# A change to a kernel

A Trainium2 kernel in Tile for eight cores. Each change is traced through the code before it is run; then its result is given, and at the end why.

## The inputs

From the reference program:

~~~python
kernel_name = 'mk_seq_preln_d1_jaxref_r8_2bed22'
~~~

The reference program's inputs, by name, type and shape, before any split over the cores:

~~~text
L0_attn_x: bfloat16 [2, 2048, 128]
L0_attn_in_proj_w: bfloat16 [128, 512]
L0_attn_conv_w: bfloat16 [256, 4]
L0_attn_conv_b: bfloat16 [256]
L0_attn_x_proj_w: bfloat16 [256, 40]
L0_attn_dt_proj_w: bfloat16 [8, 256]
L0_attn_dt_proj_b: bfloat16 [256]
L0_attn_A_log: bfloat16 [256, 16]
L0_attn_D: bfloat16 [256]
L0_attn_out_proj_w: bfloat16 [256, 128]
L0_attn_ln_g: bfloat16 [128]
L0_attn_ln_b: bfloat16 [128]
L0_ffn_centroids: bfloat16 [8, 128]
L0_ffn_gamma: bfloat16 [8, 128]
L0_ffn_beta: bfloat16 [8, 128]
L0_ffn_W1: bfloat16 [8, 512, 128]
L0_ffn_b1: bfloat16 [8, 512]
L0_ffn_W2: bfloat16 [8, 128, 512]
L0_ffn_b2: bfloat16 [8, 128]
~~~

## The kernel

This version passes the check below.

~~~python
from concourse import mybir
import concourse.bass as bass
F32 = mybir.dt.float32
BF = mybir.dt.bfloat16
U32 = mybir.dt.uint32
AF = mybir.ActivationFunctionType
OP = mybir.AluOpType
RG = [list(range(8))]
NCH = 4
TC = 512
TL = 64
PAD = 32
EPS = 1e-5
NEG = -1e30
DLY = 1
LOOK = 4
def input_shard_spec():
    return {
        "L0_attn_dt_proj_w": (None, "core_b"),
        "L0_attn_dt_proj_b": ("core_b",),
        "L0_attn_A_log": ("core_b", "hbm"),
        "L0_attn_D": ("core_b",),
    }
def kernel(tc, ins, outs):
    nc = tc.nc
    V, S, G, PE, SY = nc.vector, nc.scalar, nc.gpsimd, nc.tensor, nc.sync
    I = {k[3:]: v[tuple(slice(None) for _ in v.shape)] for k, v in ins.items()}
    out = outs[0][:, :, :]
    from contextlib import ExitStack
    with ExitStack() as st:
        P = st.enter_context(tc.sbuf_pool(name="const", bufs=1))
        W = st.enter_context(tc.sbuf_pool(name="work", bufs=2))
        DR = st.enter_context(tc.tile_pool(name="dr", bufs=1, space=bass.MemoryType.DRAM))
        PJ = st.enter_context(tc.psum_pool(name="pj", bufs=3))
        YP = st.enter_context(tc.psum_pool(name="yp", bufs=1))
        TR = st.enter_context(tc.psum_pool(name="tr", bufs=1))
        HP = st.enter_context(tc.psum_pool(name="hp", bufs=2))
        MO = st.enter_context(tc.psum_pool(name="mo", bufs=1))
        xb = P.tile([128, PAD + NCH * TC], BF, name="xb")
        w1t = P.tile([128, 8, 512], BF, name="w1t")
        w2t = P.tile([128, 8, 512], BF, name="w2t")
        mb = P.tile([128, 8, 512], BF, name="mb")
        ys = P.tile([128, NCH, 8, TL], BF, name="ys")
        yr = P.tile([128, NCH, 8, TL], BF, name="yr")
        fs_ = P.tile([128, NCH, 128], BF, name="fs_")
        fin = P.tile([128, NCH, 8, 128], BF, name="fin")
        st.enter_context(tc.manual_schedule())
        cc = st.enter_context(tc.collective(replica_groups=RG, shared_outs=[xb[:, PAD:], w1t[:], w2t[:], mb[0:32], yr[:], fin[:]], sems=3 * NCH + 2))
        SX, SW, SYR, SF, SW2 = cc.sems[0:NCH], cc.sems[NCH], cc.sems[NCH + 1:2 * NCH + 1], cc.sems[2 * NCH + 1:3 * NCH + 1], cc.sems[3 * NCH + 1]
        one = P.tile([128, 1], F32, name="one")
        G.memset(one[:], 1.0)
        idf = P.tile([128, 128], F32, name="idf")
        G.memset(idf[:], 1.0)
        G.affine_select(out=idf[:], in_=idf[:], compare_op=OP.is_equal, fill=0.0, base=0,
                        pattern=[[-1, 128]], channel_multiplier=1)
        nh = P.tile([128, 8], F32, name="nh")
        G.memset(nh[:], -0.5)
        iou = P.tile([128, 8], U32, name="iou")
        G.iota(iou[:], pattern=[[1, 8]], base=0, channel_multiplier=0)
        ohT = [P.tile([128, 128], BF, name=f"ohT{k}") for k in range(2)]
        pidg = G.partition_id()
        gb = (pidg >> 1) & 1
        go = 1 - gb
        rowa = P.tile([6, 128], BF, name="rowa")
        G.dma_start(out=rowa[2:4, :], in_=I["attn_conv_b"].rearrange("(b d) -> b d", b=2))
        G.dma_start(out=rowa[4:5, :], in_=I["attn_dt_proj_b"].unsqueeze(0))
        G.dma_start(out=rowa[5:6, :], in_=I["attn_D"].unsqueeze(0))
        x0 = P.tile([128, 2, 4, 128], BF, name="x0")
        xv0 = I["attn_x"].rearrange("b (c p k) d -> b c p k d", c=NCH, k=4)
        SY.dma_start(out=x0[:, 0], in_=xv0[0, 0])
        SY.dma_start(out=x0[:, 1], in_=xv0[1, 0])
        rows = P.tile([10, 128], BF, name="rows")
        alog = P.tile([128, 8], BF, name="alog")
        cwb = P.tile([128, 2, 512], BF, name="cwb")
        dtw = P.tile([8, 128], BF, name="dtw")
        ip = P.tile([128, 2, 2, 128], BF, name="ip")
        wx = P.tile([128, 2, 40], BF, name="wx")
        S.dma_start(out=rowa[0:1, :], in_=I["attn_ln_g"].unsqueeze(0))
        S.dma_start(out=cwb[:].rearrange("p b f -> p (b f)"),
                    in_=I["attn_conv_w"].rearrange("d k -> (d k)").unsqueeze(0).broadcast_to((128, 1024)))
        S.dma_start(out=alog[:], in_=I["attn_A_log"][:, :])
        S.dma_start(out=rowa[1:2, :], in_=I["attn_ln_b"].unsqueeze(0))
        S.activation(one[:], one[:], AF.Sqrt)
        SY.dma_start(out=ip[:].rearrange("p z b d -> p (z b d)"), in_=I["attn_in_proj_w"][:, :])
        SY.dma_start(out=wx[:], in_=I["attn_x_proj_w"].rearrange("(b d) c -> d b c", b=2))
        pid = SY.partition_id()
        xt = P.tile([128, NCH, 128], BF, name="xt")
        xv = I["attn_x"].rearrange("b (c r t) d -> b r t c d", c=NCH, r=8)
        SY.dma_start(out=xt[0:64, :, :], in_=xv[0, bass.ds(pid, 1)].squeeze(0))
        SY.dma_start(out=xt[64:128, :, :], in_=xv[1, bass.ds(pid, 1)].squeeze(0))
        SY.dma_start(out=dtw[:], in_=I["attn_dt_proj_w"][:, :])
        w1r = P.tile([128, 4, 128], BF, name="w1r")
        SY.dma_start(out=w1r[:], in_=I["ffn_W1"][bass.ds(pid, 1)].squeeze(0).rearrange("(k f) d -> f k d", k=4))
        w2r = P.tile([128, 512], BF, name="w2r")
        SY.dma_start(out=w2r[:], in_=I["ffn_W2"][bass.ds(pid, 1)].squeeze(0))
        SY.dma_start(out=rows[0:1, :], in_=I["ffn_gamma"][bass.ds(pid, 1), :])
        SY.dma_start(out=rows[1:2, :], in_=I["ffn_beta"][bass.ds(pid, 1), :])
        SY.dma_start(out=rows[2:10, :], in_=I["ffn_centroids"][:, :])
        b1t = P.tile([32, 512], BF, name="b1t")
        SY.dma_start(out=b1t[:], in_=I["ffn_b1"][bass.ds(pid, 1), :].broadcast_to((32, 512)))
        wo = P.tile([128, 2, 128], BF, name="wo")
        SY.dma_start(out=wo[:], in_=I["attn_out_proj_w"].rearrange("(b d) m -> d b m", b=2))
        b2 = P.tile([128, 128], BF, name="b2")
        wrm = P.tile([128, 512], BF, name="wrm")
        V.memset(wrm[:], 0.0)
        V.memset(b2[:], 0.0)
        SY.dma_start(out=b2[0:8, :], in_=I["ffn_b2"][:, :])
        idb = P.tile([128, 128], BF, name="idb")
        sel = P.tile([16, 8, 128], BF, name="sel")
        avg = P.tile([128, 128], F32, name="avg")
        V.memset(xb[:, 0:PAD], 0.0)
        V.memset(avg[:], 1.0 / 128)
        pidv = V.partition_id()
        va = (pidv >> 2) & 1
        vb = (pidv >> 1) & 1
        vo = 1 - vb
        vh = pidv & 1
        pids = S.partition_id()
        sb = (pids >> 1) & 1
        so = 1 - sb
        sh = pids & 1
        def warm(k):
            for _ in range(k):
                w = PJ.tile([128, 512], F32, name="wps", tag="pj")
                PE.matmul(w[:], wrm[:, 0:128], wrm[:], start=True, stop=True)
        def lnstat(src, name):
            st6 = P.tile([128, 4, 6], F32, name="st" + name)
            mv = P.tile([128, 4, 2], F32, name="mv" + name)
            for c in range(4):
                V.bn_stats(st6[:, c, :], src[:, c, :])
            for c in range(4):
                V.bn_aggr(mv[:, c, :], st6[:, c, :])
            rs = P.tile([128, 2, 4], F32, name="rs" + name)
            V.tensor_scalar(rs[:, 0, :], mv[:, :, 1], 1.0 + EPS, EPS * EPS, OP.mult, OP.add)
            V.tensor_scalar(rs[:, 1, :], mv[:, :, 1], EPS, None, OP.add)
            return mv, rs
        warm(16)
        pa = P.tile([128, 6], F32, name="pa")
        xh = P.tile([128, 4, 128], F32, name="xh")
        x0o = x0[:, bass.ds(va, 1)].squeeze(1)
        mv0, rs0 = lnstat(x0o, "a")
        rq0 = P.tile([128, 2, 4], F32, name="rq0")
        S.activation(rq0[:], rs0[:], AF.Sqrt)
        am = P.tile([128, 8], F32, name="am")
        S.activation(am[:], alog[:], AF.Exp)
        wk = P.tile([128, 2, 4, 128], BF, name="wk")
        for j, v in ((0, gb), (1, go)):
            G.tensor_tensor(wk[:, j, :, :], ip[:, 0, bass.ds(v, 1), :].broadcast_to((128, 4, 128)),
                            cwb[:, bass.ds(v, 1), :].squeeze(1).rearrange("p (d k) -> p k d", k=4), OP.mult)
        for t in ohT:
            G.memset(t[:], 0.0)
        G.memset(mb[64:128].rearrange("p e f -> p (e f)").bitcast(F32), 0.0)
        wxx = P.tile([128, 2, 24], BF, name="wxx")
        for s, v in ((0, sb), (1, so)):
            S.activation(wxx[:, s, 0:8], wx[:, bass.ds(v, 1), 0:8].squeeze(1), AF.Copy)
            S.activation(wxx[:, s, 8:24].rearrange("p (s n) -> p s n", s=2),
                         wx[:, bass.ds(v, 1), 8:40].squeeze(1).rearrange("p (s h n) -> p s h n", s=2, h=2)[:, :, bass.ds(sh, 1), :].squeeze(2), AF.Copy)
        V.tensor_copy(idb[:], idf[:])
        rr0 = P.tile([128, 2, 4], F32, name="rr0")
        V.reciprocal(rr0[:], rq0[:])
        tph = [PJ.tile([128, 2, 128], F32, name="tp", tag="pj") for _ in range(2)]
        for k in range(4):
            V.tensor_scalar(xh[:, k, :], x0o[:, k, :], mv0[:, k, 0:1], rr0[:, 0, k:k + 1], OP.subtract, OP.mult)
            if k == 2:
                pps0 = TR.tile([128, 6], BF, name="pps0", tag="tr")
                PE.transpose(pps0[:], rowa[:], idb[0:6, 0:6])
            PE.transpose(tph[k // 2][:, k % 2, :], xh[:, k, :], idf[:])
        V.tensor_copy(pa[:], pps0[:])
        LNG, LNB, DTB, DD = pa[:, 0:1], pa[:, 1:2], pa[:, 4:5], pa[:, 5:6]
        xb0 = xb[:, PAD:PAD + TC].rearrange("p (t k) -> p k t", k=4)
        for j in range(2):
            V.tensor_scalar(xb0[:, 2 * j:2 * j + 2, :], tph[j][:], LNG, LNB, OP.mult, OP.add)
        wdT = P.tile([8, 2, 128], BF, name="wdT")
        wdp = HP.tile([8, 2, 128], BF, name="wdp", tag="hp")
        for s in range(2):
            PE.transpose(wdp[:, s, :], wxx[:, s, 0:8], idb[:])
        S.activation(wdT[:], wdp[:], AF.Copy)
        wdq = HP.tile([128, 2, 128], F32, name="wdq", tag="hp")
        for s in range(2):
            PE.matmul(wdq[:, s, :], wdT[:, s, :], dtw[:], start=True, stop=True)
        S.activation(one[:], one[:], AF.Silu)
        CB = P.tile([128, 2], F32, name="cb")
        V.tensor_copy(CB[:, 0:1], pa[:, 2:4][:, bass.ds(vb, 1)])
        V.tensor_copy(CB[:, 1:2], pa[:, 2:4][:, bass.ds(vo, 1)])
        mv, rsb = lnstat(xt, "b")
        rr = P.tile([128, 2, 4], F32, name="rr")
        G.tensor_tensor(rr[:, 0, 1:4], rsb[:, 0, 1:4], nh[:, 0:3], OP.pow)
        G.memset(mb[32:64].rearrange("p e f -> p (e f)").bitcast(F32), 0.0)
        wd = P.tile([128, 2, 2, 128], BF, name="wd")
        V.tensor_copy(wd[:, 0], wdq[:])
        V.tensor_tensor(wd[:, 1], wdq[:], wd[:, 0], OP.subtract)
        wz = P.tile([128, 128], BF, name="wz")
        xs = P.tile([128, NCH, 2, 4, TL], BF, name="xs")
        tpx = MO.tile([128, 3, 128], F32, name="tpx", tag="mop")
        def xn_prep():
            for c in range(1, NCH):
                V.tensor_scalar(xh[:, c, :], xt[:, c, :], mv[:, c, 0:1], rr[:, 0, c:c + 1], OP.subtract, OP.mult)
                PE.transpose(tpx[:, c - 1, :], xh[:, c, :], idf[:])
        def xn_send(c):
            src = tpx[:, c - 1, :].rearrange("p (a t) -> p a t", a=2).unsqueeze(2).broadcast_to((128, 2, 4, TL))
            V.tensor_scalar(xs[:, c], src, LNG, LNB, OP.mult, OP.add)
            dst = xb[:, PAD + c * TC:PAD + (c + 1) * TC].rearrange("p (r t) -> p r t", r=8)
            inc = cc.remote_dma_broadcast_einops(dst, xs[:, c].rearrange("p a x t -> p (a x) t"), remote_sem=SX[c],
                                                 rearrange="R p S f -> S p R f")
            cc.wait_inc(SX[c], inc, acquire=[xb[:, PAD + c * TC:PAD + (c + 1) * TC]])
        ddg = P.tile([128, 128], BF, name="ddg")
        dh = P.tile([128, 1], F32, name="dh")
        ic = P.tile([32, 2], F32, name="ic")
        btb = P.tile([128, 32], BF, name="btb")
        cen = P.tile([128, 8], F32, name="cen")
        pc = P.tile([128, 10], F32, name="pc")
        GAM, BET, CEN = pc[:, 0:1], pc[:, 1:2], pc[:, 2:10]
        def diag():
            V.tensor_scalar(dh[:], DD, 0.5, None, OP.mult)
            V.tensor_scalar(ddg[:], idb[:], dh[:], None, OP.mult)
        def late_params():
            pps = TR.tile([128, 10], BF, name="pps", tag="tr")
            PE.transpose(pps[:], rows[:], idb[0:10, 0:10])
            V.tensor_copy(pc[:], pps[:])
            V.tensor_copy(btb[:], pc[:, 1:2].broadcast_to((128, 32)))
        def centroids():
            cm = TR.tile([128, 8], F32, name="cm", tag="tr")
            PE.matmul(cm[:], avg[:], CEN, start=True, stop=True)
            V.tensor_tensor(cen[:], CEN, cm[:], OP.subtract)
        uo = P.tile([128, NCH, TC], BF, name="uo")
        ux = P.tile([128, NCH, TC], BF, name="ux")
        zs = P.tile([128, NCH, TC], F32, name="zs")
        dbc = P.tile([16, NCH, TC], BF, name="dbc")
        de = P.tile([128, NCH, TC], F32, name="de")
        du = P.tile([128, NCH, TC], BF, name="du")
        xv1 = P.tile([128, NCH, 128], F32, name="xv1")
        def conv(c, s, pool=PJ, tag="pj"):
            dst = (uo, ux)[s]
            ps = pool.tile([128, TC], F32, name="ps" if tag == "pj" else tag, tag=tag)
            for k in range(4):
                o = PAD + c * TC - 3 + k
                PE.matmul(ps[:], wk[:, s, k, :], xb[:, o:o + TC], start=(k == 0), stop=(k == 3))
            S.activation(dst[:, c, :], ps[:], AF.Silu, bias=CB[:, s:s + 1])
        def zproj(c):
            ps = PJ.tile([128, TC], F32, name="ps", tag="pj")
            PE.matmul(ps[:], wz[:], xb[:, PAD + c * TC:PAD + (c + 1) * TC], start=True, stop=True)
            S.activation(zs[:, c, :], ps[:], AF.Silu)
        dps = {}
        def dtproj(c):
            ps = PJ.tile([128, TC], F32, name="psd", tag="pj")
            for i, (x, s, j) in enumerate(((uo, 0, 0), (uo, 0, 1), (ux, 1, 0), (ux, 1, 1))):
                PE.matmul(ps[:], wd[:, j, s, :], x[:, c, :], start=(i == 0), stop=(i == 3))
            dps[c] = ps
        xps = {}
        def xproj(c):
            ps = PJ.tile([16, TC], F32, name="psx", tag="pj")
            PE.matmul(ps[:], wxx[:, 0, 8:24], uo[:, c, :], start=True, stop=False)
            PE.matmul(ps[:], wxx[:, 1, 8:24], ux[:, c, :], start=False, stop=True)
            xps[c] = ps
            if c > 1:
                S.activation(dbc[:, c, :], ps[:], AF.Copy)
        def xcopy(c):
            V.tensor_copy(dbc[:, c, :], xps[c][:])
        def softplus(c):
            S.activation(de[:, c, :], dps[c][:], AF.Softplus, bias=DTB)
        def dumul(c):
            (V if c <= 1 else G).tensor_tensor(du[:, c, :], de[:, c, :], uo[:, c, :], OP.mult)
        bc = {}
        scr = {}
        def bstore(c):
            scr[c] = DR.tile([16, TC], BF, name=f"scr{c}")
            SY.dma_start(out=scr[c][:], in_=dbc[:, c, :])
        def bload(c, *parts, after=None):
            for s in parts:
                bc[c, s] = W.tile([128, 4, TC], BF, name=f"bc{s}")
                ld = SY.dma_start(out=bc[c, s][:], in_=scr[c][s * 4:s * 4 + 4, :].unsqueeze(0).broadcast_to((128, 4, TC)))
                if after is not None:
                    tc.add_manual_dep(ld.ins, after.ins.name, mybir.DependencyInfo(mybir.DependencyClass.Sync, mybir.DependencyReason.DATA),
                                      reason="keeps the DMA queues free for the exchange")
        das, hh, yps = {}, {}, {}
        def expo(c, n):
            da = W.tile([128, TC], F32, name="da", bufs=8)
            S.activation(da[:], de[:, c, :], AF.Exp, scale=am[:, n:n + 1])
            das[c, n] = da
        bps = {}
        def bsel(n):
            bps[n] = HP.tile([128, TC], F32, name="bp", tag="hp")
            PE.matmul(bps[n][:], sel[:, n, :], dbc[:, 0, :], start=True, stop=True)
        dbs = {}
        def dbu(c, n):
            db = W.tile([128, TC], BF, name="db", bufs=4)
            V.tensor_tensor(db[:], du[:, c, :], bps[n][:] if c == 0 and n < 4 else bc[c, n // 4][:, n % 4, :], OP.mult)
            dbs[c, n] = db
        def scan(c, n):
            h = W.tile([128, TC], BF, name="h", bufs=12)
            init = 0.0 if c == 0 else hh[c - 1, n][:, TC - 1:TC]
            si[c, n] = V.tensor_tensor_scan(h[:], das[c, n][:], dbs[c, n][:], init, OP.mult, OP.add)
            hh[c, n] = h
            if c > 0 or n > 1:
                qmul(c, n)
        def qmul(c, n):
            q = W.tile([128, TC], BF, name="q", bufs=8)
            (V if c == NCH - 1 and n == 7 else G).tensor_tensor(q[:], hh[c, n][:], bc[c, 2 + n // 4][:, n % 4, :], OP.mult)
            qs[c, n] = q
        qs, si = {}, {}
        def acc(i):
            c, n = i // 8, i % 8
            if n == 0:
                yps[c] = YP.tile([128, TC], F32, name="yp")
                PE.matmul(yps[c][:], ddg[:], uo[:, c, :], start=True, stop=False)
            PE.matmul(yps[c][:], idb[:], qs[c, n][:], start=False, stop=(n == 7))
        def yout(c):
            V.tensor_tensor(ys[:, c].rearrange("p s t -> p (s t)"), yps[c][:], zs[:, c, :], OP.mult)
            inc = cc.remote_dma_broadcast_einops(yr[:, c], ys[:, c], remote_sem=SYR[c], rearrange="R p S f -> S p R f")
            cc.wait_inc(SYR[c], inc, acquire=[yr[:, c]])
        m = {}
        def moe_steps(c):
            d = m[c] = {}
            t = lambda name, sh, dt=F32: d.setdefault(name, W.tile(sh, dt, name=name))
            tail = c == NCH - 1
            def po():
                d["po"] = TR.tile([128, 128], F32, name="po", tag="tr")
                for a in range(2):
                    for k in range(4):
                        PE.matmul(d["po"][a * 64:(a + 1) * 64, :], yr[:, c, 4 * a + k, :], wo[:, k // 2, :], start=(k == 0), stop=(k == 3))
            def x1():
                V.tensor_tensor(t("x1", [128, 128])[:], d["po"][:], xv1[:, c, :], OP.add)
                tp = TR.tile([128, 128], F32, name="tpf", tag="tr")
                PE.transpose(tp[:], d["x1"][:], idf[:])
                S.activation(t("xT", [128, 128])[:], tp[:], AF.Copy)
                if not tail:
                    score()
            def score():
                d["sc"] = TR.tile([128, 8], F32, name="sc", tag="tr")
                PE.matmul(d["sc"][:], d["xT"][:], cen[:], start=True, stop=True)
            def stats():
                V.bn_stats(t("s6", [128, 6])[:], d["x1"][:])
            def var():
                V.bn_aggr(t("m2", [128, 2])[:], d["s6"][:])
                r2, m2 = t("r2", [128, 2]), d["m2"]
                V.tensor_scalar(r2[:, 0:1], m2[:, 1:2], 1.0 + EPS, EPS * EPS, OP.mult, OP.add)
                V.tensor_scalar(r2[:, 1:2], m2[:, 1:2], EPS, None, OP.add)
                G.tensor_tensor(t("r3", [128, 2])[:], r2[:], nh[:, 0:2], OP.pow)
            def norm():
                x1, m2, r3 = d["x1"], d["m2"], d["r3"]
                V.tensor_scalar(t("fb", [128, 128], BF)[:], x1[:], m2[:, 0:1], r3[:, 0:1], OP.subtract, OP.mult)
                fbp = PJ.tile([128, 128], BF, name="fbp", tag="pj")
                PE.transpose(fbp[:], d["fb"][:], idb[:])
                S.activation(t("fbT", [128, 128], BF)[:], fbp[:], AF.Copy)
                t("hd", [128, 32, 128], BF)
            def resid():
                x1, m2, r3 = d["x1"], d["m2"], d["r3"]
                G.tensor_scalar(t("f", [128, 128])[:], x1[:], m2[:, 0:1], r3[:, 1:2], OP.subtract, OP.mult)
                G.tensor_tensor(x1[:], x1[:], d["f"][:], OP.add)
            def top():
                if tail:
                    d["scs"] = d["sc"]
                else:
                    V.tensor_copy(t("scs", [128, 8])[:], d["sc"][:])
                V.max(t("mx", [128, 8])[:], d["scs"][:])
            def gate():
                V.tensor_scalar(t("al", [128, 1])[:], d["mx"][:, 0:1], d["r3"][:, 1:2], None, OP.mult)
                S.activation(d["al"][:], d["al"][:], AF.Exp, scale=-1.0)
            def onehot():
                V.max_index(t("ix", [128, 8], U32)[:], d["mx"][:], d["scs"][:])
                V.tensor_tensor(t("oh", [128, 8], BF)[:], iou[:], d["ix"][:, 0:1].broadcast_to((128, 8)), OP.is_equal)
                ohp = PJ.tile([8, 128], BF, name="ohp", tag="pj")
                PE.transpose(ohp[:], d["oh"][:], idb[:])
                S.activation(ohT[c % 2][0:8, :], ohp[:], AF.Copy)
            def gate0():
                V.tensor_scalar(d["al"][:], d["al"][:], 1.0, None, OP.add)
            def gate1():
                V.reciprocal(d["al"][:], d["al"][:])
            e = lambda *ks: (lambda: [m5(c, k) for k in ks])
            out = lambda: m6(c)
            d["e"] = e
            if tail:
                p = m[c - 1]["e"]
                return {0: [po, x1, p(6), score, stats, var, p(7), top, onehot, norm, resid, gate, p(8), lambda: m6(c - 1),
                            e(0), gate0, gate1, e(1, 2, 3, 4, 5, 6, 7, 8), out]}
            if c == NCH - 2:
                return {6: [po], 7: [x1, stats], 8: [var], 9: [top], 10: [norm, onehot], 11: [e(0), resid], 12: [e(1)], 13: [gate, e(2)],
                        14: [e(3)], 16: [e(4), gate0, gate1, e(5)]}
            if c == 1:
                return {8: [po], 9: [x1, stats], 10: [var], 11: [top], 12: [norm, onehot], 13: [gate, resid, e(0)], 14: [e(1)], 15: [e(2)], 16: [e(3)],
                        17: [e(4)], 18: [gate0, e(5)], 19: [gate1, e(6)], 20: [e(7)], 21: [e(8)], 24: [out]}
            return {8: [po], 9: [x1, stats], 10: [var], 11: [top], 12: [norm, onehot], 13: [gate, resid], 14: [e(0)], 15: [e(1)], 16: [e(2)],
                    17: [e(3)], 19: [gate0, e(4)], 20: [e(5)], 21: [gate1], 22: [e(6)], 23: [e(7)], 24: [e(8)], 27: [out]}
        def m5(c, e):
            d = m[c]
            if e < 8:
                hp = HP.tile([128, 4, 128], F32, name="hp", tag="hp")
                for k in range(4):
                    PE.matmul(hp[:, k, :], w1t[:, e, k * 128:(k + 1) * 128], d["fbT"][:], start=True, stop=False)
                    PE.matmul(hp[:, k, :], mb[:, e, k * 128:(k + 1) * 128], ohT[c % 2][:], start=False, stop=True)
                if c == NCH - 1 and e % 2 or c == NCH - 2 and e == 5:
                    V.tensor_scalar(d["hd"][:, e * 4:e * 4 + 4, :], hp[:], 0.0, None, OP.max)
                else:
                    S.activation(d["hd"][:, e * 4:e * 4 + 4, :], hp[:], AF.Relu)
            if e == 0:
                d["mo"] = MO.tile([128, 128], F32, name="mop", tag="mop")
                PE.matmul(d["mo"][:], ohT[c % 2][:], b2[:], start=True, stop=False)
            else:
                for j in range(4 * (e - 1), 4 * e):
                    PE.matmul(d["mo"][:], d["hd"][:, j, :], w2t[:, e - 1, (j % 4) * 128:(j % 4 + 1) * 128],
                              start=False, stop=(j == 31))
        ov = out.rearrange("b (c r t) d -> c b t r d", c=NCH, r=8)
        def m6(c):
            d = m[c]
            V.scalar_tensor_tensor(fs_[:, c, :], d["mo"][:], d["al"][:], d["x1"][:], OP.mult, OP.add)
            inc = cc.remote_dma_broadcast_einops(fin[:, c], fs_[:, c], remote_sem=SF[c], repeat="R p f -> S p R f")
            cc.wait_inc(SF[c], inc, acquire=[fin[:, c]])
            for b in range(2):
                (SY, S)[b if c == NCH - 1 else 0].dma_start(out=ov[c, b], in_=fin[b * 64:(b + 1) * 64, c])
        wn = P.tile([128, 1024], BF, name="wn")
        wr = P.tile([128, 512], BF, name="wr")
        bm = P.tile([32, 512], BF, name="bm")
        t1s = []
        def weights0():
            t1 = TR.tile([128, 1024], BF, name="t1", tag="tr")
            for k in range(4):
                PE.transpose(t1[:, k * 128:(k + 1) * 128], w1r[:, k, :], idb[:])
                PE.transpose(t1[:, 512 + k * 128:512 + (k + 1) * 128], w2r[:, k * 128:(k + 1) * 128], idb[:])
            t1s.append(t1)
        def weights():
            t1, = t1s
            V.tensor_copy(wr[:], t1[:, 0:512])
            V.tensor_copy(wn[:, 512:1024], t1[:, 512:1024])
            V.tensor_scalar(wn[:, 0:512], wr[:], GAM, None, OP.mult)
        def bias():
            bp = TR.tile([32, 512], F32, name="bp1", tag="tr")
            PE.matmul(bp[:], btb[:], wr[:], start=True, stop=False)
            PE.matmul(bp[:], idb[0:32, 0:32], b1t[:], start=False, stop=True)
            bps[-1] = bp
        def bias1():
            bp = bps[-1]
            V.memset(ic[:], 0.0)
            V.tensor_copy(ic[:, 0:1], idf[0:32, bass.ds(pidv, 1)])
            V.tensor_scalar(ic[0:8, 1:2], ic[0:8, 0:1], 1.0, -NEG, OP.subtract, OP.mult)
            V.tensor_scalar(bm[:], bp[:], ic[:, 0:1], ic[:, 1:2], OP.mult, OP.add)
        def w1_send():
            inc = cc.remote_dma_broadcast_einops(w1t[:], wn[:, 0:512], remote_sem=SW, repeat="R p f -> S p R f")
            cc.wait_inc(SW, inc, acquire=[w1t[:]])
        def w2_send():
            inc = cc.remote_dma_broadcast_einops(w2t[:], wn[:, 512:1024], remote_sem=SW2, repeat="R p f -> S p R f")
            inc += cc.remote_dma_broadcast_einops(mb[0:32], bm[:], remote_sem=SW2, repeat="R p f -> S p R f")
            cc.wait_inc(SW2, inc, acquire=[w2t[:], mb[0:32]])
        def xres(c):
            G.tensor_scalar(xv1[:, c, :], xt[:, c, :], mv[:, c, 0:1], rr[:, 1, c:c + 1], OP.subtract, OP.mult)
            G.tensor_tensor(xv1[:, c, :], xv1[:, c, :], xt[:, c, :], OP.add)
        conv(0, 0)
        conv(0, 1)
        S.activation(one[:], one[:], AF.Softplus)
        V.tensor_scalar(am[:], am[:], -1.0, None, OP.mult)
        V.tensor_copy(wz[:], ip[:, 1, bass.ds(vb, 1), :].squeeze(1))
        V.tensor_copy(sel[:, 0:4], idb[0:16, 0:4].unsqueeze(2).broadcast_to((16, 4, 128)))
        late_params()
        dtproj(0)
        xn_prep()
        xproj(0)
        xn_send(1)
        V.tensor_copy(dbc[:, 0, :], xps[0][:])
        weights0()
        bstore(0)
        bsel(0)
        bsel(1)
        softplus(0)
        dumul(0)
        dbu(0, 0)
        xn_send(2)
        xn_send(3)
        bload(0, 2, 1)
        for n in range(8):
            expo(0, n)
        block = [lambda: (bsel(2), conv(1, 0), conv(1, 1), zproj(0), weights(), bsel(3), conv(2, 0, MO, "mop"), bload(0, 3), qmul(0, 0)),
                 lambda: (conv(2, 1), xproj(1), bias(), conv(3, 0, HP, "hp"), qmul(0, 1), diag()),
                 lambda: (xcopy(1), bstore(1), bload(1, 0, 2, 1, 3), zproj(1), conv(3, 1, HP, "hp")),
                 lambda: (zproj(2), zproj(3), bias1()), lambda: (centroids(), dtproj(1), warm(1)),
                 lambda: (softplus(1), dtproj(2), dumul(1)),
                 lambda: (softplus(2), dtproj(3), softplus(3), [expo(1, k) for k in range(LOOK)], [acc(k) for k in range(5)], warm(2)),
                 lambda: (acc(5), acc(6), warm(2), w1_send())]
        steps = {}
        def moe(slot):
            for p in range(NCH):
                if p in steps:
                    for f in steps[p].get(slot - 16 * (p + 1), ()):
                        f()
        for c in range(NCH):
            if c > 0:
                steps[c - 1] = moe_steps(c - 1)
            for n in range(8):
                i = c * 8 + n
                last = c == 0 and n == 7
                if i + 1 < NCH * 8 and not last:
                    dbu((i + 1) // 8, (i + 1) % 8)
                if c == 3 and n == 1:
                    yout(2)
                moe(2 * i)
                scan(c, n)
                if n == 1 and 0 < c < 3:
                    yout(c - 1)
                    if c == 1:
                        w2_send()
                if c == 0:
                    block[n]()
                    if n == 2:
                        G.tensor_tensor(rr[:, 1, :], rsb[:, 1, :], nh[:, 0:4], OP.pow)
                else:
                    acc(i - DLY)
                    warm(((3, 3, 3, 3, 3, 3, 3, 0), (0, 0, 0, 0, 2, 3, 0, 0), (0, 0, 0, 2, 2, 0, 0, 0))[c - 1][n])
                    if n == 0:
                        xres(c - 1)
                    if n == 3 and c < 3:
                        dumul(c + 1)
                    if i + LOOK < NCH * 8:
                        expo((i + LOOK) // 8, (i + LOOK) % 8)
                    if n == 2 and c < 3:
                        xproj(c + 1)
                        bstore(c + 1)
                    if 3 <= n < 7 and c + 1 < NCH:
                        bload(c + 1, (0, 2, 1, 3)[n - 3], after=si[c, n])
                if last:
                    dbu(1, 0)
                moe(2 * i + 1)
        xres(NCH - 1)
        acc(NCH * 8 - 1)
        yout(NCH - 1)
        moe(2 * NCH * 8)
        for f in moe_steps(NCH - 1)[0]:
            f()
~~~

## The check

Each version is built for the chip and then run in the instruction-level simulator with its race detector on. The run must end, and the outputs must be finite and agree with the reference within bounds. A version can fail by a data race, a semaphore race, a deadlock, NaN or inf, wrong values, a read of memory that it has not written, or a refusal by the build. The simulator fills memory that was never written with NaN and refuses most reads of bytes that still belong to an earlier tile. Tile gives a tile its slot at its first write; tiles of one tag take their slots in the order in which the code first writes them, while other ready work may be reordered; a deadlock over slots is found when the kernel is built.

## Change 1, to the kernel above

~~~diff
--- before.py
+++ after.py
@@ -55,16 +55,19 @@
                         pattern=[[-1, 128]], channel_multiplier=1)
         nh = P.tile([128, 8], F32, name="nh")
         G.memset(nh[:], -0.5)
+        neg = P.tile([128, 1], F32, name="neg")
+        G.memset(neg[:], -1.0)
         iou = P.tile([128, 8], U32, name="iou")
         G.iota(iou[:], pattern=[[1, 8]], base=0, channel_multiplier=0)
         ohT = [P.tile([128, 128], BF, name=f"ohT{k}") for k in range(2)]
         pidg = G.partition_id()
         gb = (pidg >> 1) & 1
         go = 1 - gb
-        rowa = P.tile([6, 128], BF, name="rowa")
-        G.dma_start(out=rowa[2:4, :], in_=I["attn_conv_b"].rearrange("(b d) -> b d", b=2))
-        G.dma_start(out=rowa[4:5, :], in_=I["attn_dt_proj_b"].unsqueeze(0))
-        G.dma_start(out=rowa[5:6, :], in_=I["attn_D"].unsqueeze(0))
+        rowa = P.tile([2, 128], BF, name="rowa")
+        rowb = P.tile([4, 128], BF, name="rowb")
+        G.dma_start(out=rowb[0:2, :], in_=I["attn_conv_b"].rearrange("(b d) -> b d", b=2))
+        G.dma_start(out=rowb[2:3, :], in_=I["attn_dt_proj_b"].unsqueeze(0))
+        G.dma_start(out=rowb[3:4, :], in_=I["attn_D"].unsqueeze(0))
         x0 = P.tile([128, 2, 4, 128], BF, name="x0")
         xv0 = I["attn_x"].rearrange("b (c p k) d -> b c p k d", c=NCH, k=4)
         SY.dma_start(out=x0[:, 0], in_=xv0[0, 0])
@@ -76,10 +79,10 @@
         ip = P.tile([128, 2, 2, 128], BF, name="ip")
         wx = P.tile([128, 2, 40], BF, name="wx")
         S.dma_start(out=rowa[0:1, :], in_=I["attn_ln_g"].unsqueeze(0))
+        S.dma_start(out=rowa[1:2, :], in_=I["attn_ln_b"].unsqueeze(0))
         S.dma_start(out=cwb[:].rearrange("p b f -> p (b f)"),
                     in_=I["attn_conv_w"].rearrange("d k -> (d k)").unsqueeze(0).broadcast_to((128, 1024)))
         S.dma_start(out=alog[:], in_=I["attn_A_log"][:, :])
-        S.dma_start(out=rowa[1:2, :], in_=I["attn_ln_b"].unsqueeze(0))
         S.activation(one[:], one[:], AF.Sqrt)
         SY.dma_start(out=ip[:].rearrange("p z b d -> p (z b d)"), in_=I["attn_in_proj_w"][:, :])
         SY.dma_start(out=wx[:], in_=I["attn_x_proj_w"].rearrange("(b d) c -> d b c", b=2))
@@ -161,11 +164,11 @@
         tph = [PJ.tile([128, 2, 128], F32, name="tp", tag="pj") for _ in range(2)]
         for k in range(4):
             V.tensor_scalar(xh[:, k, :], x0o[:, k, :], mv0[:, k, 0:1], rr0[:, 0, k:k + 1], OP.subtract, OP.mult)
-            if k == 2:
-                pps0 = TR.tile([128, 6], BF, name="pps0", tag="tr")
-                PE.transpose(pps0[:], rowa[:], idb[0:6, 0:6])
+            if k == 1:
+                pps0 = TR.tile([128, 2], BF, name="pps0", tag="tr")
+                PE.transpose(pps0[:], rowa[:], idb[0:2, 0:2])
             PE.transpose(tph[k // 2][:, k % 2, :], xh[:, k, :], idf[:])
-        V.tensor_copy(pa[:], pps0[:])
+        V.tensor_copy(pa[:, 0:2], pps0[:])
         LNG, LNB, DTB, DD = pa[:, 0:1], pa[:, 1:2], pa[:, 4:5], pa[:, 5:6]
         xb0 = xb[:, PAD:PAD + TC].rearrange("p (t k) -> p k t", k=4)
         for j in range(2):
@@ -179,6 +182,9 @@
         for s in range(2):
             PE.matmul(wdq[:, s, :], wdT[:, s, :], dtw[:], start=True, stop=True)
         S.activation(one[:], one[:], AF.Silu)
+        pps1 = TR.tile([128, 4], BF, name="pps1", tag="tr")
+        PE.transpose(pps1[:], rowb[:], idb[0:4, 0:4])
+        V.tensor_copy(pa[:, 2:6], pps1[:])
         CB = P.tile([128, 2], F32, name="cb")
         V.tensor_copy(CB[:, 0:1], pa[:, 2:4][:, bass.ds(vb, 1)])
         V.tensor_copy(CB[:, 1:2], pa[:, 2:4][:, bass.ds(vo, 1)])
@@ -191,14 +197,16 @@
         V.tensor_tensor(wd[:, 1], wdq[:], wd[:, 0], OP.subtract)
         wz = P.tile([128, 128], BF, name="wz")
         xs = P.tile([128, NCH, 2, 4, TL], BF, name="xs")
+        xa = P.tile([128, NCH, 128], BF, name="xa")
         tpx = MO.tile([128, 3, 128], F32, name="tpx", tag="mop")
         def xn_prep():
             for c in range(1, NCH):
                 V.tensor_scalar(xh[:, c, :], xt[:, c, :], mv[:, c, 0:1], rr[:, 0, c:c + 1], OP.subtract, OP.mult)
                 PE.transpose(tpx[:, c - 1, :], xh[:, c, :], idf[:])
         def xn_send(c):
-            src = tpx[:, c - 1, :].rearrange("p (a t) -> p a t", a=2).unsqueeze(2).broadcast_to((128, 2, 4, TL))
-            V.tensor_scalar(xs[:, c], src, LNG, LNB, OP.mult, OP.add)
+            src = xa[:, c, :].rearrange("p (a t) -> p a t", a=2).unsqueeze(2).broadcast_to((128, 2, 4, TL))
+            V.tensor_scalar(xa[:, c], tpx[:, c - 1, :], LNG, LNB, OP.mult, OP.add)
+            G.tensor_copy(xs[:, c], src)
             dst = xb[:, PAD + c * TC:PAD + (c + 1) * TC].rearrange("p (r t) -> p r t", r=8)
             inc = cc.remote_dma_broadcast_einops(dst, xs[:, c].rearrange("p a x t -> p (a x) t"), remote_sem=SX[c],
                                                  rearrange="R p S f -> S p R f")
@@ -252,10 +260,8 @@
             PE.matmul(ps[:], wxx[:, 0, 8:24], uo[:, c, :], start=True, stop=False)
             PE.matmul(ps[:], wxx[:, 1, 8:24], ux[:, c, :], start=False, stop=True)
             xps[c] = ps
-            if c > 1:
+            if c > 0:
                 S.activation(dbc[:, c, :], ps[:], AF.Copy)
-        def xcopy(c):
-            V.tensor_copy(dbc[:, c, :], xps[c][:])
         def softplus(c):
             S.activation(de[:, c, :], dps[c][:], AF.Softplus, bias=DTB)
         def dumul(c):
@@ -282,9 +288,11 @@
             bps[n] = HP.tile([128, TC], F32, name="bp", tag="hp")
             PE.matmul(bps[n][:], sel[:, n, :], dbc[:, 0, :], start=True, stop=True)
         dbs = {}
-        def dbu(c, n):
-            db = W.tile([128, TC], BF, name="db", bufs=4)
-            V.tensor_tensor(db[:], du[:, c, :], bps[n][:] if c == 0 and n < 4 else bc[c, n // 4][:, n % 4, :], OP.mult)
+        def dbu(c, n, eng=V):
+            if (c, n) in dbs:
+                return
+            db = W.tile([128, TC], BF, name="db", bufs=4) if eng is V else W.tile([128, TC], BF, name="dbg")
+            eng.tensor_tensor(db[:], du[:, c, :], bps[n][:] if c == 0 and n < 4 else bc[c, n // 4][:, n % 4, :], OP.mult)
             dbs[c, n] = db
         def scan(c, n):
             h = W.tile([128, TC], BF, name="h", bufs=12)
@@ -345,8 +353,10 @@
                 t("hd", [128, 32, 128], BF)
             def resid():
                 x1, m2, r3 = d["x1"], d["m2"], d["r3"]
-                G.tensor_scalar(t("f", [128, 128])[:], x1[:], m2[:, 0:1], r3[:, 1:2], OP.subtract, OP.mult)
-                G.tensor_tensor(x1[:], x1[:], d["f"][:], OP.add)
+                f = t("f", [128, 2])
+                G.tensor_scalar(f[:, 0:1], r3[:, 1:2], 1.0, None, OP.add)
+                G.tensor_scalar(f[:, 1:2], m2[:, 0:1], r3[:, 1:2], -1.0, OP.mult, OP.mult)
+                S.activation(x1[:], x1[:], AF.Identity, scale=f[:, 0:1], bias=f[:, 1:2])
             def top():
                 if tail:
                     d["scs"] = d["sc"]
@@ -354,7 +364,7 @@
                     V.tensor_copy(t("scs", [128, 8])[:], d["sc"][:])
                 V.max(t("mx", [128, 8])[:], d["scs"][:])
             def gate():
-                V.tensor_scalar(t("al", [128, 1])[:], d["mx"][:, 0:1], d["r3"][:, 1:2], None, OP.mult)
+                G.tensor_scalar(t("al", [128, 1])[:], d["mx"][:, 0:1], d["r3"][:, 1:2], None, OP.mult)
                 S.activation(d["al"][:], d["al"][:], AF.Exp, scale=-1.0)
             def onehot():
                 V.max_index(t("ix", [128, 8], U32)[:], d["mx"][:], d["scs"][:])
@@ -363,9 +373,9 @@
                 PE.transpose(ohp[:], d["oh"][:], idb[:])
                 S.activation(ohT[c % 2][0:8, :], ohp[:], AF.Copy)
             def gate0():
-                V.tensor_scalar(d["al"][:], d["al"][:], 1.0, None, OP.add)
+                G.tensor_scalar(d["al"][:], d["al"][:], 1.0, None, OP.add)
             def gate1():
-                V.reciprocal(d["al"][:], d["al"][:])
+                G.tensor_tensor(d["al"][:], d["al"][:], neg[:], OP.pow)
             e = lambda *ks: (lambda: [m5(c, k) for k in ks])
             out = lambda: m6(c)
             d["e"] = e
@@ -377,7 +387,7 @@
                 return {6: [po], 7: [x1, stats], 8: [var], 9: [top], 10: [norm, onehot], 11: [e(0), resid], 12: [e(1)], 13: [gate, e(2)],
                         14: [e(3)], 16: [e(4), gate0, gate1, e(5)]}
             if c == 1:
-                return {8: [po], 9: [x1, stats], 10: [var], 11: [top], 12: [norm, onehot], 13: [gate, resid, e(0)], 14: [e(1)], 15: [e(2)], 16: [e(3)],
+                return {9: [po], 10: [x1, stats], 11: [var, top], 12: [norm, onehot], 13: [gate, resid, e(0)], 14: [e(1)], 15: [e(2)], 16: [e(3)],
                         17: [e(4)], 18: [gate0, e(5)], 19: [gate1, e(6)], 20: [e(7)], 21: [e(8)], 24: [out]}
             return {8: [po], 9: [x1, stats], 10: [var], 11: [top], 12: [norm, onehot], 13: [gate, resid], 14: [e(0)], 15: [e(1)], 16: [e(2)],
                     17: [e(3)], 19: [gate0, e(4)], 20: [e(5)], 21: [gate1], 22: [e(6)], 23: [e(7)], 24: [e(8)], 27: [out]}
@@ -420,7 +430,7 @@
         def weights():
             t1, = t1s
             V.tensor_copy(wr[:], t1[:, 0:512])
-            V.tensor_copy(wn[:, 512:1024], t1[:, 512:1024])
+            S.activation(wn[:, 512:1024], t1[:, 512:1024], AF.Copy)
             V.tensor_scalar(wn[:, 0:512], wr[:], GAM, None, OP.mult)
         def bias():
             bp = TR.tile([32, 512], F32, name="bp1", tag="tr")
@@ -432,7 +442,7 @@
             V.memset(ic[:], 0.0)
             V.tensor_copy(ic[:, 0:1], idf[0:32, bass.ds(pidv, 1)])
             V.tensor_scalar(ic[0:8, 1:2], ic[0:8, 0:1], 1.0, -NEG, OP.subtract, OP.mult)
-            V.tensor_scalar(bm[:], bp[:], ic[:, 0:1], ic[:, 1:2], OP.mult, OP.add)
+            S.activation(bm[:], bp[:], AF.Identity, scale=ic[:, 0:1], bias=ic[:, 1:2])
         def w1_send():
             inc = cc.remote_dma_broadcast_einops(w1t[:], wn[:, 0:512], remote_sem=SW, repeat="R p f -> S p R f")
             cc.wait_inc(SW, inc, acquire=[w1t[:]])
@@ -440,9 +450,14 @@
             inc = cc.remote_dma_broadcast_einops(w2t[:], wn[:, 512:1024], remote_sem=SW2, repeat="R p f -> S p R f")
             inc += cc.remote_dma_broadcast_einops(mb[0:32], bm[:], remote_sem=SW2, repeat="R p f -> S p R f")
             cc.wait_inc(SW2, inc, acquire=[w2t[:], mb[0:32]])
+        def xscale():
+            G.tensor_tensor(rr[:, 1, :], rsb[:, 1, :], nh[:, 0:4], OP.pow)
+            G.tensor_tensor(xsc[:, 1, :], mv[:, :, 0], rr[:, 1, :], OP.mult)
+            G.tensor_scalar(xsc[:, 1, :], xsc[:, 1, :], -1.0, None, OP.mult)
+            G.tensor_scalar(xsc[:, 0, :], rr[:, 1, :], 1.0, None, OP.add)
+        xsc = P.tile([128, 2, 4], F32, name="xsc")
         def xres(c):
-            G.tensor_scalar(xv1[:, c, :], xt[:, c, :], mv[:, c, 0:1], rr[:, 1, c:c + 1], OP.subtract, OP.mult)
-            G.tensor_tensor(xv1[:, c, :], xv1[:, c, :], xt[:, c, :], OP.add)
+            S.activation(xv1[:, c, :], xt[:, c, :], AF.Identity, scale=xsc[:, 0, c:c + 1], bias=xsc[:, 1, c:c + 1])
         conv(0, 0)
         conv(0, 1)
         S.activation(one[:], one[:], AF.Softplus)
@@ -469,11 +484,11 @@
             expo(0, n)
         block = [lambda: (bsel(2), conv(1, 0), conv(1, 1), zproj(0), weights(), bsel(3), conv(2, 0, MO, "mop"), bload(0, 3), qmul(0, 0)),
                  lambda: (conv(2, 1), xproj(1), bias(), conv(3, 0, HP, "hp"), qmul(0, 1), diag()),
-                 lambda: (xcopy(1), bstore(1), bload(1, 0, 2, 1, 3), zproj(1), conv(3, 1, HP, "hp")),
-                 lambda: (zproj(2), zproj(3), bias1()), lambda: (centroids(), dtproj(1), warm(1)),
+                 lambda: (bstore(1), bload(1, 0, 2, 1, 3), zproj(1), conv(3, 1, HP, "hp")),
+                 lambda: (zproj(2), zproj(3)), lambda: (dtproj(1), warm(1)),
                  lambda: (softplus(1), dtproj(2), dumul(1)),
                  lambda: (softplus(2), dtproj(3), softplus(3), [expo(1, k) for k in range(LOOK)], [acc(k) for k in range(5)], warm(2)),
-                 lambda: (acc(5), acc(6), warm(2), w1_send())]
+                 lambda: (acc(5), acc(6), warm(2), bias1(), centroids(), w1_send())]
         steps = {}
         def moe(slot):
             for p in range(NCH):
@@ -499,12 +514,14 @@
                 if c == 0:
                     block[n]()
                     if n == 2:
-                        G.tensor_tensor(rr[:, 1, :], rsb[:, 1, :], nh[:, 0:4], OP.pow)
+                        xscale()
                 else:
                     acc(i - DLY)
                     warm(((3, 3, 3, 3, 3, 3, 3, 0), (0, 0, 0, 0, 2, 3, 0, 0), (0, 0, 0, 2, 2, 0, 0, 0))[c - 1][n])
                     if n == 0:
                         xres(c - 1)
+                    if n == 2:
+                        dbu(c, 6, G)
                     if n == 3 and c < 3:
                         dumul(c + 1)
                     if i + LOOK < NCH * 8:
~~~

### Trace

1. The hunks, in order.
   - New `neg` [128,1] holds -1.0.
   - `rowa` shrinks to 2 rows and `rowb` [4,128] is new. The `ln_b` load moves earlier.
   - `pps0` becomes [128,2] at k == 1. `pps1` [128,4] (tag "tr") fills `pa[:,2:6]`.
   - `xn_send` goes through the new `xa`, with a GpSimd copy into `xs`.
   - `xcopy` is dropped, and `xproj(1)` copies on ScalarE.
   - `dbu` gains an engine argument, a guard and tile `dbg`.
   - `resid` uses `f` [128,2] and an in-place Identity.
   - `gate`, `gate0` and `gate1` move to GpSimd.
   - The c == 1 MoE slots shift: po 8 to 9, x1 and stats 9 to 10, var 10 to 11.
   - `weights` and `bias1` each move one operation to ScalarE.
   - `xscale`/`xsc` are new and `xres` moves to ScalarE.
   - `bias1` and `centroids` move to block[7]. `dbu(c, 6, G)` is added at n == 2.

2. Is every column of `pa` written before its read? Columns 0:2 come from `rowa` (g, b) and are read as LNG and LNB after `V.tensor_copy(pa[:, 0:2], pps0[:])`. `rowb` rows 0:2 are the conv bias, row 2 is dt bias and row 3 is D. They land in columns 2,3,4,5, which matches `pa[:, 2:4]`, DTB and DD. The copy stands before the first `CB` copy. Both transposes have even bf16 counts (2 and 4), starting on a word, so the paired two-byte writes that the Trainium skill describes under PSUM land at their own addresses.

3. Slots of "tr" (1 buffer): pps0, pps1, pps, t1, bp1, cm, then po of chunk 0. pps1 waits for the VectorE copy of pps0, which precedes it. bp1 is now held from block[1] to block[7]. Does anything claim "tr" in between? Blocks 2 to 6 claim pj, hp and yp only, and `steps` is empty while c = 0. In block[7], `bias1()` stands before `centroids()`, so cm follows the reader of bp1. The first po comes at slot 16+8 = 24. No cycle.

4. `bias1`: `ic` is set by memset, the column copy and the 8-row scalar operation, all before `S.activation(bm[:], bp[:], AF.Identity, scale=..., bias=...)`. The value is bp·ic0 + ic1, as before: 0·bp - 1e30 for the other experts' rows and 0 for rows 8 to 31. That is finite. `w2_send` at c = 1, n = 1 comes later, so `bm` is written in time. `cen` is first read by `score` at slot 25, after block[7].

5. `weights`: `t1` is 1024 bf16 = 2048 B, one bank. VectorE reads columns 0:512 and ScalarE reads 512:1024. The Trainium skill on PSUM counts even two readers of one bank and quadrant as a collision. Is the pair ordered? Both access the same tile, and Tile serializes same-bank accesses by two engines within one tensor. Does the extra wait form a loop? ScalarE's copy needs only the old transposes and VectorE's `wr` copy. VectorE's `wr` copy sits after scan(0,0) and needs nothing from that ScalarE copy. PE's `bias()` waits on both. The question closes.

6. `xn_send`: VectorE writes `xa[:, c]` [128,128] from `tpx`, then GpSimd copies it with a [128,2,4,64] view into `xs[:, c]`, which has the same shape. GpSimd touches only SBUF. GpSimd order is copy(1), dumul(0), copy(2), copy(3). VectorE order is xa(1), the dbc copy, dbu(0,0), xa(2), xa(3). dumul(0) needs softplus(0), which depends on none of the sends. The broadcast reads `xs` after its writer. `tpx` is released before `conv(2, 0, MO, "mop")`.

7. `xproj(1)`: the condition `c > 0` now covers c = 1, so `dbc[:,1]` is written in block[1] and `bstore(1)` reads it in block[2]. c = 0 keeps its explicit VectorE copy.

8. `dbu(c, 6, G)`.
   - c = 1, n = 2: `bc[1,1]` was created in block[2] and `du[:,1]` in block[5].
   - c = 2: `bload(2, 1)` was issued at c = 1, n = 5.
   - c = 3: likewise, and `dumul(3)` ran at c = 2, n = 3.
   - At n = 5 the VectorE call for (c,6) finds its key and returns, and scan(c,6) uses the stored tile.
   - `dbg` has 2 slots. The third tile, (3,6), waits for scan(1,6), long done.
   - Could GpSimd stall in a cycle? It waits behind qmul(c,2), which needs scan(c,2), an instruction already ahead of scan(c,6) on VectorE. No.
   - No PSUM operand, since `bps` is only for c == 0.

9. `resid`: f0 = 1+r and f1 = m·r·(-1), so x1·f0 + f1 = x1 + (x1-m)·r, the old value. The in-place write follows the reads in stats, transpose and norm in every schedule: 12 then 13, 10 then 11, and in the tail norm then resid. `xres` has the same algebra, with `xsc[:,1]` = -mean·r and `xsc[:,0]` = 1+r. `xsc` is created before block[2] runs, written by GpSimd at n = 2, and first read at c = 1, n = 0. The Trainium skill warns that consecutive Pool instructions do not order different cores; here Tile adds the waits between the operations on `xsc`.

10. Gate: the max is already in SBUF, even for the tail. al = exp(-mx·r), then +1, then raised to -1. The base exceeds 1, so the result is finite and equals the reciprocal. The tail keeps gate0 and gate1 before `out`.

11. c == 1 slots: po 41, x1 42, var and top 43, norm 44. Chunk 0's `out` is at 16+27 = 43 and chunk 1's first `mo` at 45, so "mop" is free. "tr" is next claimed at 48+6 = 54, after `sc` is read at 43.

12. Space in bytes per partition: shared buffers 46144, early loads and constants 15792, small tiles about 1000 (up to 1400 padded). The weights and `xs`/`xa` group is 11360, the chunk arrays 34816, wn/wr/bm 4096. Work pool: bc 32768, da 16384, db 4096, dbg 2048, h 12288, q 8192, MoE about 20096. The sum is about 209480 against about 208 KiB (usable by the Trainium skill's SBUF page). It fits by about 3.5 KB; `f` shrinking pays back about 1 KB. PSUM stays at eight banks.

13. No fault has been found. The riskiest new access is the ScalarE read of `t1` beside VectorE's read of the same bank, closed by same-tile bank ordering. Next is the long hold of bp1, closed by `bias1(), centroids()` in that order. The forecast is a pass, with some doubt over the narrow space.

Verdict before the run: it passes the check (chance of passing: 88 in 100).

### Result

The version passed the check.

## Why change 1 passed

A near version deadlocked:

~~~text
concourse.bass_interp.DeadlockException: Deadlock detected!
Tile cm_528 (needed by I-529, InstMatmult from kernel.py::231) is waiting for a slot of tag 'tr' of pool 'tr' (bufs=1); all of that tag's slots are held by bp1_468.
If the tiles on a line above must be live at the same time, raise bufs= for their tag or give some of them another tag.
Core 0, ins I-530, InstTensorTensor from kernel.py::232 deadlocked waiting for instruction I-529, InstMatmult from kernel.py::231 to complete in instruction I-530
Core 0, ins I-532, InstMatmult from kernel.py::255 deadlocked waiting for instruction I-529, InstMatmult from kernel.py::231 to start in instruction I-532
[cut]
~~~

From that version to this one:

~~~diff
--- before.py
+++ after.py
@@ -486,8 +486,8 @@
                  lambda: (conv(2, 1), xproj(1), bias(), conv(3, 0, HP, "hp"), qmul(0, 1), diag()),
                  lambda: (bstore(1), bload(1, 0, 2, 1, 3), zproj(1), conv(3, 1, HP, "hp")),
-                 lambda: (zproj(2), zproj(3)), lambda: (centroids(), dtproj(1), warm(1)),
+                 lambda: (zproj(2), zproj(3)), lambda: (dtproj(1), warm(1)),
                  lambda: (softplus(1), dtproj(2), dumul(1)),
                  lambda: (softplus(2), dtproj(3), softplus(3), [expo(1, k) for k in range(LOOK)], [acc(k) for k in range(5)], warm(2)),
-                 lambda: (acc(5), acc(6), warm(2), bias1(), w1_send())]
+                 lambda: (acc(5), acc(6), warm(2), bias1(), centroids(), w1_send())]
         steps = {}
         def moe(slot):
~~~

The place most likely to break is the single slot of tag "tr". `bias()` in block[1] creates `bp1`, and its only reader is `bias1()`, which this change moves from block[3] to block[7]. Until that read is issued the slot stays held. `centroids()` asks for the same slot with `cm`.

What keeps it right is the last block entry, `bias1(), centroids(), w1_send()`, with block[4] reduced to `(dtproj(1), warm(1))`. The reader of `bp1` is written before the first write of `cm`, and blocks 2 to 6 claim nothing of "tr". The next claimant, `po` of chunk 0, comes at slot 24.

The near version kept `centroids()` in block[4] while `bias1()` stood in block[7]. Its message says that `cm_528` waits for a slot of tag 'tr' (bufs=1) held by `bp1_468`. I-529, the `cm` matmul, therefore never starts. I-530, the InstTensorTensor that reads `cm`, waits for it to complete, and I-532, an InstMatmult, waits for it to start. I-530 stands on VectorE ahead of the `ic` writes of `bias1()`, and the read of `bp1` needs `ic`, so the only instruction that would free the slot is never reached. The cut message does not print that last link; it follows from the order of the code.

The deciding rule comes from the message and the code: with `bufs=1` the tag's slot stays held until its holder's last use (here the read of `bp1`), so where `tc.manual_schedule()` keeps each engine in the written order, neither that use nor what it needs may stand behind an instruction that waits for the next tile of the tag.

The trace in hindsight. The forecast was right. Step 3 decided it: it followed `bp1` from block[1] to block[7] and found "`bias1()` stands before `centroids()`", which is exactly the order the near version lacked.

Step 12 is not exact: its 15792 for early loads and constants leaves out the 256 bytes of the new `rowb`, so its total should be about 209736, still under about 208 KiB. The build's acceptance settles the space doubt, not that figure. The run also agrees with step 5 for the simulator: no conflict on the bank of `t1` was reported. On a chip that is not run; the reasoning there rests on same-bank serialization within one tile.

Step 6 is false in one detail: it puts dumul(0) in the GpSimd order, but `(V if c <= 1 else G)` sends it to VectorE, between the `dbc` copy and dbu(0,0). Its conclusion stands, since softplus(0) depends on none of the sends.

To carry over. When the reader of a PSUM tile in a one-buffer tag is moved later in a kernel under `tc.manual_schedule()`, list every tile of that tag first written between the old and new place, and check that each comes after the moved reader.
